# Start-up order of the first expert tile across the tensor, scalar and vector engines in a fused layer-norm, modulation and top-2 MoE kernel

A Trainium2 kernel in raw Bass, reviewed for correctness before it was run.

## The reference

~~~python
import numpy as np
import jax
import jax.numpy as jnp
def _softmax(x, axis=-1):
    return jax.nn.softmax(x, axis=axis)
def _gelu(x):
    return jax.nn.gelu(x, approximate=True)
def _silu(x):
    return jax.nn.silu(x)
def _sigmoid(x):
    return jax.nn.sigmoid(x)
def _layernorm(x, axis=-1, eps=1e-05):
    m = jnp.mean(x, axis=axis, keepdims=True)
    v = jnp.var(x, axis=axis, keepdims=True)
    return (x - m) / jnp.sqrt(v + eps)
def _scatter_add(tgt, idx, src, axis=0):
    return tgt.at[idx].add(src)
def _segment_sum(src, seg, n):
    return jax.ops.segment_sum(src, seg, n)
kernel_name = 'mk_cond_seq_d1_seqx_r4_0988b1'
def setup_inputs(seed: int=0):
    np.random.seed(seed)
    _w = jnp.asarray
    def _rec_inputs():
        import jax
        import jax.numpy as jnp
        _rk = jax.random.key(seed)
        x = -0.0002928 + 1 * jax.random.normal(jax.random.fold_in(_rk, 1), (8, 512, 256), jnp.float32)
        _lenS = 512 - jax.random.randint(jax.random.fold_in(_rk, 7), (8,), 0, max(1, 512 // 4) + 1, jnp.int32)
        _lenS2 = 512 - jax.random.randint(jax.random.fold_in(_rk, 8), (8,), 0, max(1, 512 // 4) + 1, jnp.int32)
        itok_B_6_14 = jax.random.randint(jax.random.fold_in(_rk, 11), (8,), 6, 15, jnp.int32)
        return (x, itok_B_6_14)
    x, itok_B_6_14 = _rec_inputs()
    def _L0_cond_setup():
        import jax, jax.numpy as jnp
        import numpy as np
        D = 256
        E = 8
        FF = 1024
        TOPK = 2
        S = 32
        SE = 64
        SH = 128
        B, T = (2, 512)
        def _forward(x, subject_ids, ln_g, ln_b, subj_emb, hyp_w1, hyp_b1, hyp_w2, hyp_b2, sty_w1, sty_b1, sty_w2, sty_b2, router_w, exp_w1, exp_b1, exp_w2, exp_b2):
            mu = x.mean(-1, keepdims=True)
            var = x.var(-1, keepdims=True)
            h = (x - mu) * jax.lax.rsqrt(var + 1e-05) * ln_g + ln_b
            m_t = h.mean(1, keepdims=True)
            v_t = h.var(1, keepdims=True)
            h_norm = (h - m_t) * jax.lax.rsqrt(v_t + 1e-08)
            se = subj_emb[subject_ids]
            hyp = jax.nn.relu(se @ hyp_w1 + hyp_b1) @ hyp_w2 + hyp_b2
            sty = jax.nn.relu(hyp @ sty_w1 + sty_b1) @ sty_w2 + sty_b2
            gamma, beta = jnp.split(sty, 2, axis=-1)
            gamma = jax.nn.softplus(gamma) + 1e-08
            h = h_norm * gamma[:, None, :] + beta[:, None, :]
            h_flat = h.reshape(-1, D)
            probs = jax.nn.softmax(h_flat @ router_w, axis=-1)
            gates, idx = jax.lax.top_k(probs, TOPK)
            gates = gates / gates.sum(-1, keepdims=True)
            N = h_flat.shape[0]
            combine = jnp.zeros((N, E), h_flat.dtype).at[jnp.arange(N)[:, None], idx].add(gates)
            hid = jax.nn.relu(jnp.einsum('nd,edf->nef', h_flat, exp_w1) + exp_b1)
            eout = jnp.einsum('nef,efd->ned', hid, exp_w2) + exp_b2
            y = jnp.einsum('ned,ne->nd', eout, combine)
            return x + y.reshape(x.shape)
        key = jax.random.key(seed)
        ks = jax.random.split(key, 16)
        n = lambda k, sh, s=0.02: jax.random.normal(k, sh, dtype=jnp.float32) * s
        return {'x': jax.random.normal(ks[0], (B, T, D), dtype=jnp.float32), 'subject_ids': jax.random.randint(ks[1], (B,), 0, S), 'ln_g': jnp.ones((D,), jnp.float32), 'ln_b': jnp.zeros((D,), jnp.float32), 'subj_emb': n(ks[2], (S, SE)), 'hyp_w1': n(ks[3], (SE, SH), 1.0 / np.sqrt(SE)), 'hyp_b1': jnp.zeros((SH,), jnp.float32), 'hyp_w2': n(ks[4], (SH, SH), 1.0 / np.sqrt(SH)), 'hyp_b2': jnp.zeros((SH,), jnp.float32), 'sty_w1': n(ks[5], (SH, SH // 2), 1.0 / np.sqrt(SH)), 'sty_b1': jnp.zeros((SH // 2,), jnp.float32), 'sty_w2': n(ks[6], (SH // 2, 2 * D), 1.0 / np.sqrt(SH // 2)), 'sty_b2': jnp.zeros((2 * D,), jnp.float32), 'router_w': n(ks[7], (D, E), 1.0 / np.sqrt(D)), 'exp_w1': n(ks[8], (E, D, FF), 1.0 / np.sqrt(D)), 'exp_b1': jnp.zeros((E, FF), jnp.float32), 'exp_w2': n(ks[9], (E, FF, D), 1.0 / np.sqrt(FF)), 'exp_b2': jnp.zeros((E, D), jnp.float32)}
    _L0_cond_all = _L0_cond_setup()
    _L0_cond_in = {k: v for k, v in _L0_cond_all.items() if k in ('ln_g', 'ln_b', 'subj_emb', 'hyp_w1', 'hyp_b1', 'hyp_w2', 'hyp_b2', 'sty_w1', 'sty_b1', 'sty_w2', 'sty_b2', 'router_w', 'exp_w1', 'exp_b1', 'exp_w2', 'exp_b2')}
    del _L0_cond_all
    return {'x': x, 'itok_B_6_14': itok_B_6_14, 'L0_cond_ln_g': _L0_cond_in['ln_g'], 'L0_cond_ln_b': _L0_cond_in['ln_b'], 'L0_cond_subj_emb': _L0_cond_in['subj_emb'], 'L0_cond_hyp_w1': _L0_cond_in['hyp_w1'], 'L0_cond_hyp_b1': _L0_cond_in['hyp_b1'], 'L0_cond_hyp_w2': _L0_cond_in['hyp_w2'], 'L0_cond_hyp_b2': _L0_cond_in['hyp_b2'], 'L0_cond_sty_w1': _L0_cond_in['sty_w1'], 'L0_cond_sty_b1': _L0_cond_in['sty_b1'], 'L0_cond_sty_w2': _L0_cond_in['sty_w2'], 'L0_cond_sty_b2': _L0_cond_in['sty_b2'], 'L0_cond_router_w': _L0_cond_in['router_w'], 'L0_cond_exp_w1': _L0_cond_in['exp_w1'], 'L0_cond_exp_b1': _L0_cond_in['exp_b1'], 'L0_cond_exp_w2': _L0_cond_in['exp_w2'], 'L0_cond_exp_b2': _L0_cond_in['exp_b2']}
def reference(x, itok_B_6_14, L0_cond_ln_g, L0_cond_ln_b, L0_cond_subj_emb, L0_cond_hyp_w1, L0_cond_hyp_b1, L0_cond_hyp_w2, L0_cond_hyp_b2, L0_cond_sty_w1, L0_cond_sty_b1, L0_cond_sty_w2, L0_cond_sty_b2, L0_cond_router_w, L0_cond_exp_w1, L0_cond_exp_b1, L0_cond_exp_w2, L0_cond_exp_b2):
    import jax
    import jax.numpy as jnp
    def _L0_cond_ref(x, subject_ids, ln_g, ln_b, subj_emb, hyp_w1, hyp_b1, hyp_w2, hyp_b2, sty_w1, sty_b1, sty_w2, sty_b2, router_w, exp_w1, exp_b1, exp_w2, exp_b2):
        import jax, jax.numpy as jnp
        import numpy as np
        D = 256
        E = 8
        FF = 1024
        TOPK = 2
        S = 32
        SE = 64
        SH = 128
        B, T = (2, 512)
        def _forward(x, subject_ids, ln_g, ln_b, subj_emb, hyp_w1, hyp_b1, hyp_w2, hyp_b2, sty_w1, sty_b1, sty_w2, sty_b2, router_w, exp_w1, exp_b1, exp_w2, exp_b2):
            mu = x.mean(-1, keepdims=True)
            var = x.var(-1, keepdims=True)
            h = (x - mu) * jax.lax.rsqrt(var + 1e-05) * ln_g + ln_b
            m_t = h.mean(1, keepdims=True)
            v_t = h.var(1, keepdims=True)
            h_norm = (h - m_t) * jax.lax.rsqrt(v_t + 1e-08)
            se = subj_emb[subject_ids]
            hyp = jax.nn.relu(se @ hyp_w1 + hyp_b1) @ hyp_w2 + hyp_b2
            sty = jax.nn.relu(hyp @ sty_w1 + sty_b1) @ sty_w2 + sty_b2
            gamma, beta = jnp.split(sty, 2, axis=-1)
            gamma = jax.nn.softplus(gamma) + 1e-08
            h = h_norm * gamma[:, None, :] + beta[:, None, :]
            h_flat = h.reshape(-1, D)
            probs = jax.nn.softmax(h_flat @ router_w, axis=-1)
            gates, idx = jax.lax.top_k(probs, TOPK)
            gates = gates / gates.sum(-1, keepdims=True)
            N = h_flat.shape[0]
            combine = jnp.zeros((N, E), h_flat.dtype).at[jnp.arange(N)[:, None], idx].add(gates)
            hid = jax.nn.relu(jnp.einsum('nd,edf->nef', h_flat, exp_w1) + exp_b1)
            eout = jnp.einsum('nef,efd->ned', hid, exp_w2) + exp_b2
            y = jnp.einsum('ned,ne->nd', eout, combine)
            return x + y.reshape(x.shape)
        return _forward(x, subject_ids, ln_g, ln_b, subj_emb, hyp_w1, hyp_b1, hyp_w2, hyp_b2, sty_w1, sty_b1, sty_w2, sty_b2, router_w, exp_w1, exp_b1, exp_w2, exp_b2)
    x = _L0_cond_ref(x, itok_B_6_14, L0_cond_ln_g, L0_cond_ln_b, L0_cond_subj_emb, L0_cond_hyp_w1, L0_cond_hyp_b1, L0_cond_hyp_w2, L0_cond_hyp_b2, L0_cond_sty_w1, L0_cond_sty_b1, L0_cond_sty_w2, L0_cond_sty_b2, L0_cond_router_w, L0_cond_exp_w1, L0_cond_exp_b1, L0_cond_exp_w2, L0_cond_exp_b2)
    return x
_drawn_inputs = setup_inputs
def setup_inputs(seed=0):
    import zlib
    import numpy as np
    out = dict(_drawn_inputs(seed))
    spreads = {'L0_cond_ln_g': (1.0, 0.2),
     'L0_cond_ln_b': (0.0, 0.1),
     'L0_cond_hyp_b1': (0.0, 0.1),
     'L0_cond_hyp_b2': (0.0, 0.1),
     'L0_cond_sty_b1': (0.0, 0.1),
     'L0_cond_sty_b2': (0.0, 0.1),
     'L0_cond_exp_b1': (0.0, 0.1),
     'L0_cond_exp_b2': (0.0, 0.1)}
    factors = {}
    for name, (base, spread) in spreads.items():
        noise = np.random.default_rng([zlib.crc32(name.encode()), seed]).standard_normal(out[name].shape)
        drawn = base * np.exp(spread * noise) if base else spread * noise
        out[name] = jnp.asarray(drawn.astype(out[name].dtype))
    for name, factor in factors.items():
        out[name] = (out[name] * factor).astype(out[name].dtype)
    return out
~~~

## The kernel before

This version passed the check below.

Parts that the change does not touch are left out, as marked.

~~~python
from contextlib import ExitStack
import concourse.bass as bass
from concourse import mybir
F32 = mybir.dt.float32
F16 = mybir.dt.float16
I32 = mybir.dt.int32
ALU = mybir.AluOpType
ACT = mybir.ActivationFunctionType
AX_X = mybir.AxisListType.X
P = 128
B, T, D = 8, 512, 256
E, FF = 8, 1024
NSUBJ, SE, SH = 32, 64, 128
N = B * T
KD = D // P
FC = FF // P
JB = T // P
NJ = N // P
NBLK = E * NJ
NH = NBLK // P
TILES = (2 * N + E * (P - 1)) // P
ROWS = N + P + 8
HROW = D + E
WSCALE = 64.0
LN_EPS, T_EPS = 1e-5, 1e-8
UNIT = 2 * FF
UNITS = 2 * E
NSTAGE = 4
VEC_ROWS = 75
V_LNG, V_LNB, V_HB1, V_HB2, V_SB1, V_SB2 = 64, 66, 68, 69, 70, 71
C_ID, C_SLOT, C_NEGT, C_SLOTCOL, C_Q, C_DJ, C_DESC, C_TOK2, C_T128 = 0, 128, 256, 328, 400, 401, 405, 413, 415
C_END = C_T128 + 72
def moe_kernel(nc, x, ids, ln_g, ln_b, subj_emb, hyp_w1, hyp_b1, hyp_w2, hyp_b2, sty_w1, sty_b1,
               sty_w2, sty_b2, router_w, exp_w1, exp_b1, exp_w2, exp_b2, consts, consts16, out):
    h_dram = nc.dram_tensor("h_rows", (ROWS, HROW), F32).ap()
# ... lines 36 to 43 left out
    with ExitStack() as ctx:
        def sb(name, shape, dt=F32):
            return ctx.enter_context(nc.sbuf_tensor(name, shape, dt))
        def sem(name):
            return ctx.enter_context(nc.semaphore(name))
# ... lines 49 to 111 left out
        banks = [ctx.enter_context(nc.psum_tensor(f"bank{i}", [P, 512], F32)) for i in range(8)]
# ... lines 113 to 151 left out
        s_wsc, s_wlast = sem("last_weights_scaled"), sem("last_w_lo_ready")
        s_et = sem("tile_experts_ready")
        s_step, s_tab, s_tok = sem("slot_steps_ready"), sem("slot_table_done"), sem("slot_tokens_ready")
        s_gh = [sem(f"rows_gathered{i}") for i in range(2)]
# ... lines 156 to 293 left out
                scatter(t - 2, t % 2)
                gather(t + 3, 1 - t % 2)
            with gp.Fori(4, TILES - 5, 2) as i:
                for par in range(2):
                    scatter(i + par - 2, par)
                    gather(i + par + 3, 1 - par)
            for t in range(TILES - 5, TILES + 2):
                scatter(t - 2, (t - 2) % 2)
                if t + 3 < TILES:
                    gather(t + 3, (t + 3) % 2)
            gp.wait_ge(s_sc, 16 * TILES)
        @block.scalar
        def _(act):
            def style_softplus():
                act.wait_ge(s_small_v, 10)
                nc.scalar.activation(sp[:, 2, :], sp[:, 1, :], ACT.Exp).then_inc(s_small_a, 1)
                act.wait_ge(s_small_v, 11)
                nc.scalar.activation(sp[:, 4, :], sp[:, 3, :], ACT.Ln).then_inc(s_small_a, 1)
            def deviation(b, par):
                act.wait_ge(s_lnv, b + 1)
                nc.scalar.activation(lnv[:, par, 1, :], lnv[:, par, 0, :], ACT.Sqrt).then_inc(s_sd, 1)
            def normalise(b, par):
                act.wait_ge(s_nrm, b + 1)
                if not (isinstance(b, int) and b < 2):
                    act.wait_ge(s_tr, b - 1)
                for j in range(JB):
                    ins = nc.scalar.activation(xn[:, par, j * D:(j + 1) * D], xs[:, par, j * D:(j + 1) * D], ACT.Identity,
                                               bias=lnv[:, par, 3, j:j + 1], scale=lnv[:, par, 2, j:j + 1])
                ins.then_inc(s_xn, 1)
            def affine(b, par):
                act.wait_ge(s_tr, b + 1)
                if not (isinstance(b, int) and b < 2):
                    act.wait_ge(s_log, b - 1)
                for k in range(KD):
                    ins = nc.scalar.activation(hT[:, par, k * T:(k + 1) * T], bk_T[k][:, :], ACT.Identity,
                                               bias=vcol[:, V_LNB + k:V_LNB + k + 1], scale=vcol[:, V_LNG + k:V_LNG + k + 1])
                ins.then_inc(s_hT, 1)
            def time_deviation(b, par):
                act.wait_ge(s_tst, b + 1)
                nc.scalar.activation(tnv[:, par, 1, :], tnv[:, par, 0, :], ACT.Sqrt).then_inc(s_tsd, 1)
            def rows(b, par):
                act.wait_ge(s_back, b + 1)
                if not (isinstance(b, int) and b < 2):
                    act.wait_ge(s_hst[par], (b - par) * 8)
                for g in range(2):
                    ins = nc.scalar.activation(hrow[:, par, g * 512:(g + 1) * 512], bk_back[g][:, :], ACT.Copy)
                ins.then_inc(s_hrow, 1)
            def w_hi(g, slot):
                act.wait_ge(s_w[slot], 16 * g + 16)
                nc.scalar.activation(whi[:, bass.ds(g * (NSTAGE * UNIT) + slot * UNIT, UNIT)], stage[:, slot, :],
                                     ACT.Copy, scale=WSCALE).then_inc(s_whi, 1)
            deviation(0, 0)
            normalise(0, 0)
            deviation(1, 1)
            act.wait_ge(s_small_v, 1)
            affine(0, 0)
            normalise(1, 1)
            style_softplus()
            w_hi(0, 0)
            w_hi(0, 1)
            with act.Fori(1, B // 2) as g:
                for par in range(2):
                    b = g * 2 + par
                    time_deviation(b - 2, par)
                    affine(b - 1, 1 - par)
                    w_hi(g - 1 + par, 2 - 2 * par)
                    deviation(b, par)
                    normalise(b, par)
                    w_hi(g - 1 + par, 3 - 2 * par)
                    rows(b - 2, par)
            time_deviation(B - 2, 0)
            affine(B - 1, 1)
            time_deviation(B - 1, 1)
            rows(B - 2, 0)
            def router_exp(part, a, b):
                act.wait_ge(s_d, part + 1)
                nc.scalar.activation(ex[:, a:b], d1[:, a:b], ACT.Exp).then_inc(s_exp, 1)
            def last_weights(u):
                w_hi(u // NSTAGE, u % NSTAGE)
                at = stage[:, u % NSTAGE, :]
                nc.scalar.activation(at, at, ACT.Copy, scale=WSCALE).then_inc(s_wsc, 1)
            router_exp(0, 0, (B - 2) * JB * E)
            last_weights(UNITS - 2)
            rows(B - 1, 1)
            router_exp(1, (B - 2) * JB * E, NJ * E)
            last_weights(UNITS - 1)
            def relu(t, half, b1_t):
                act.wait_ge(s_hm, 2 * t + half + 1)
                for c in range(4 * half, 4 * half + 4):
                    ins = nc.scalar.activation(hid32[:, c * P:(c + 1) * P], bk_hid[half][:, (c - 4 * half) * P:(c - 4 * half + 1) * P],
                                               ACT.Relu, bias=vcol[:, bass.ds(b1_t * FC + c, 1)], scale=1.0 / WSCALE)
                ins.then_inc(s_relu, 1)
            def tile_hi(t, par):
                act.wait_ge(s_gt, t + 1)
                nc.scalar.activation(hThi[:, par, :], bk_g[:, 0:D], ACT.Copy).then_inc(s_hi, 1)
            def gate_y(t, par):
                act.wait_ge(s_ys, t + 1)
                if not (isinstance(t, int) and t < 2):
                    act.wait_ge(s_sc, t * 16 - 16)
                nc.scalar.activation(yout[:, par, :], ysum[:, par, :], ACT.Copy, scale=gates[:, bass.ds(t, 1)]).then_inc(s_yo, 1)
            act.wait_ge(s_et, 1)
            def step(t, par, e):
                relu(t, 0, e)
                if not (isinstance(t, int) and t + 1 == TILES):
                    tile_hi(t + 1, 1 - par)
                if not (isinstance(t, int) and t < 2):
                    gate_y(t - 2, par)
                relu(t, 1, e)
            tile_hi(0, 0)
            es = experts(act, 0)
            for t in range(4):
                step(t, t % 2, es[2 + t])
            with act.Fori(4, TILES - 3, 4) as i:
                es = experts(act, i)
                for q in range(4):
                    step(i + q, q % 2, es[2 + q])
            es = experts(act, TILES - 3)
            for t in range(TILES - 3, TILES):
                step(t, t % 2, es[t - TILES + 5])
            for t in range(TILES, TILES + 2):
                gate_y(t - 2, t % 2)
        @block.tensor
        def _(pe):
            pe.wait_ge(s_cst, 16)
            def transposes(b, par):
                pe.wait_ge(s_xn, b + 1)
                if not (isinstance(b, int) and b == 0):
                    pe.wait_ge(s_hT, b)
                for k in range(KD):
                    for j in range(JB):
                        ins = nc.tensor.transpose(bk_T[k][:, j * P:(j + 1) * P], xn[:, par, j * D + k * P:j * D + (k + 1) * P], ident)
                ins.then_inc(s_tr, 1)
            def back(b, par):
                pe.wait_ge(s_h2, b + 1)
                if not (isinstance(b, int) and b == 0):
                    pe.wait_ge(s_hrow, b)
                for j in range(JB):
                    for k in range(KD):
                        at = (j % 2) * D + k * P
                        ins = nc.tensor.transpose(bk_back[j // 2][:, at:at + P], hT[:, par, k * T + j * P:k * T + (j + 1) * P], ident)
                ins.then_inc(s_back, 1)
                if not (isinstance(b, int) and b < 2):
                    pe.wait_ge(s_lgc, b - 1)
                for j in range(JB):
                    for k in range(KD):
                        ins = nc.tensor.matmul(bk_log[par][:, j * E:(j + 1) * E], hT[:, par, k * T + j * P:k * T + (j + 1) * P],
                                               rw[:, k * E:(k + 1) * E], start=(k == 0), stop=(k == KD - 1))
                ins.then_inc(s_log, 1)
            transposes(0, 0)
            pe.wait_ge(s_par, 16 * 12)
            nc.tensor.transpose(bk_small[:, 0:VEC_ROWS], vrows[0:VEC_ROWS, :], ident[0:VEC_ROWS, 0:VEC_ROWS]).then_inc(s_small_pe, 1)
            pe.wait_ge(s_se, 16)
            nc.tensor.transpose(bk_cnt[0:SE, 0:B], se[:, :], ident[0:B, 0:B]).then_inc(s_small_pe, 1)
            pe.wait_ge(s_small_v, 2)
            nc.tensor.matmul(bk_small[:, 0:B], hw1[:, :], sT[0:SE, 0, :], start=True, stop=True).then_inc(s_small_pe, 1)
            pe.wait_ge(s_small_v, 3)
            nc.tensor.matmul(bk_cnt[:, 0:B], hw2[:, :], sT[:, 1, :], start=True, stop=True).then_inc(s_small_pe, 1)
            pe.wait_ge(s_small_v, 4)
            nc.tensor.matmul(bk_small[0:SH // 2, 0:B], sw1[:, :], sT[:, 2, :], start=True, stop=True).then_inc(s_small_pe, 1)
            pe.wait_ge(s_small_v, 5)
            for c in range(4):
                ins = nc.tensor.matmul(bk_cnt[:, c * B:(c + 1) * B], sw2[:, c * P:(c + 1) * P], sT[0:SH // 2, 3, :], start=True, stop=True)
            ins.then_inc(s_small_pe, 1)
            transposes(1, 1)
            back(0, 0)
            transposes(2, 0)
            back(1, 1)
            with pe.Fori(3, B - 1, 2) as i:
                transposes(i, 1)
                back(i - 1, 0)
                transposes(i + 1, 0)
                back(i, 1)
            transposes(B - 1, 1)
            back(B - 2, 0)
            back(B - 1, 1)
            pe.wait_ge(s_cst16, 16)
            pe.wait_ge(s_sel, 2)
            nc.tensor.matmul(bk_cnt[:, 0:NBLK], ones16, selh[:, 1:NBLK + 1], start=True, stop=True).then_inc(s_cnt, 1)
            pe.wait_ge(s_ds, 1)
            for h in range(NH):
                ins = nc.tensor.matmul(bk_small[:, h * P:(h + 1) * P], dsel[:, h * P:(h + 1) * P], upto, start=True, stop=True)
            ins.then_inc(s_dp, 1)
            def slot_table(t, par):
                if isinstance(t, int) and t < 3:
                    pe.wait_ge(s_step, t + 1)
                    if t > 0:
                        pe.wait_ge(s_tok, t)
                for h in range(NH):
                    ins = nc.tensor.matmul(bk_tab[:, 0:P + 2], step16[:, par, h, :], table[:, h, :], start=(h == 0), stop=(h == NH - 1))
                ins.then_inc(s_tab, 1)
            def tile_transpose(t, par):
                if isinstance(t, int):
                    pe.wait_ge(s_gh[par], 16 * (t // 2 + 1))
                else:
                    pe.wait_ge(s_gh[par], (t - par) * 8 + 16)
                for k in range(KD):
                    ins = nc.tensor.transpose(bk_g[:, k * P:(k + 1) * P], hg[:, par, k * P:(k + 1) * P], ident)
                ins.then_inc(s_gt, 1)
            def products(half, t, par, e, ty, par_y, e_y):
                yhalf = 1 - half
                if t is not None and half == 0:
                    pe.wait_ge(s_lo, t + 1)
                if t is None or not (isinstance(t, int) and t == 0):
                    pe.wait_ge(s_split, 2 * t + half - 1 if t is not None else 2 * ty + yhalf + 1)
                for i in range(4):
                    if t is not None:
                        c = 4 * half + i
                        o = bk_hid[half][:, i * P:(i + 1) * P]
                        n = 0
                        for w, parts in ((whi_bytes, (hThi, hTlo)), (wlo_bytes, (hThi,))):
                            for k in range(KD):
                                lhs = weights(w, e, k * FF + c * P, P)
                                for h in parts:
                                    hid_ins = nc.tensor.matmul(o, lhs, h[:, par, k * P:(k + 1) * P], start=(n == 0), stop=(n == 3 * KD - 1))
                                    n += 1
                    if ty is not None:
                        c = 4 * yhalf + i
                        n = 3 * c
                        for h, ws in ((hidhi, (whi_bytes, wlo_bytes)), (hidlo, (whi_bytes,))):
                            for w in ws:
                                y_ins = nc.tensor.matmul(bk_y[par_y][:, 0:D], h[:, par_y, c * P:(c + 1) * P],
                                                         weights(w, e_y, UNIT + c * D, D),
                                                         start=(n == 0), stop=(n == 3 * FC - 1))
                                n += 1
                if t is not None:
                    hid_ins.then_inc(s_hm, 1)
                if ty is not None:
                    y_ins.then_inc(s_ym, 1)
            for t in range(3):
                slot_table(t, t % 2)
            pe.wait_ge(s_et, 1)
            pe.wait_ge(s_whi, UNITS)
            for slot in range(NSTAGE):
                pe.wait_ge(s_wlo[slot], len(range(slot, UNITS - 2, NSTAGE)))
            pe.wait_ge(s_wlast, 2)
            def step(t, par, es):
                def tile(u):
                    return None if isinstance(u, int) and not 0 <= u < TILES else u
                products(0, tile(t), par, es[2], tile(t - 2), par, es[0])
                if tile(t + 1) is not None:
                    tile_transpose(t + 1, 1 - par)
                if tile(t + 3) is not None:
                    slot_table(t + 3, 1 - par)
                products(1, tile(t), par, es[2], tile(t - 1), 1 - par, es[1])
            tile_transpose(0, 0)
            es = experts(pe, 0)
            for t in range(4):
                step(t, t % 2, es[t:t + 3])
            with pe.Fori(4, TILES - 3, 4) as i:
                es = experts(pe, i)
                for q in range(4):
                    step(i + q, q % 2, es[q:q + 3])
            es = experts(pe, TILES - 3)
            for t in range(TILES - 3, TILES + 1):
                step(t, t % 2, es[t - TILES + 3:][:3])
            products(0, None, 0, None, TILES - 1, 0, es[4])
        @block.vector
        def _(ve):
            links = [0]
            def link(ins):
                links[0] += 1
                ins.then_inc(s_v, 1)
                ve.wait_ge(s_v, links[0])
            V = nc.vector
            link(V.memset(selh[:, 0:1], 0.0))
            link(V.memset(start[:, 0:1], 0.0))
            gam_v = gam[:, :].rearrange("p (k b) -> p b k", k=KD)
            bet_v = bet[:, :].rearrange("p (k b) -> p b k", k=KD)
            s_vb = s_dv
            def token_stats(b, par, at):
                if isinstance(b, int):
                    ve.wait_ge(s_x[par], b // 2 * 16 + 16)
                else:
                    ve.wait_ge(s_x[par], (b - par) * 8 + 16)
                for j in range(JB):
                    ins = V.bn_stats(bns[:, j, :], xs[:, par, j * D:(j + 1) * D])
                ins.then_inc(s_vb, 1)
                ve.wait_ge(s_vb, at + 1)
                ve.memset(held_ve[:, :], 0.0)
                for j in range(JB):
                    ins = V.bn_aggr(mv[:, par, j, :], bns[:, j, :])
                ins.then_inc(s_vb, 1)
                ve.wait_ge(s_vb, at + 2)
                V.tensor_scalar(lnv[:, par, 0, :], mv[:, par, :, 1], LN_EPS, None, ALU.add).then_inc(s_lnv, 1)
            def token_norm(b, par, at):
                ve.wait_ge(s_sd, b + 1)
                V.reciprocal(lnv[:, par, 2, :], lnv[:, par, 1, :]).then_inc(s_vb, 1)
                ve.wait_ge(s_vb, at + 1)
                V.scalar_tensor_tensor(out=lnv[:, par, 3, :], in0=mv[:, par, :, 0], scalar=-1.0, in1=lnv[:, par, 2, :],
                                       op0=ALU.mult, op1=ALU.mult).then_inc(s_nrm, 1)
            def time_stats(b, par, at):
                ve.wait_ge(s_hT, b + 1)
                for k in range(KD):
                    ins = V.bn_stats(tns[:, k, :], hT[:, par, k * T:(k + 1) * T])
                ins.then_inc(s_vb, 1)
                ve.wait_ge(s_vb, at + 1)
                ve.memset(held_ve[:, :], 0.0)
                for k in range(KD):
                    ins = V.bn_aggr(tmv[:, par, k, :], tns[:, k, :])
                ins.then_inc(s_vb, 1)
                ve.wait_ge(s_vb, at + 2)
                V.tensor_scalar(tnv[:, par, 0, :], tmv[:, par, :, 1], T_EPS, None, ALU.add).then_inc(s_tst, 1)
            def modulation(b, par, at):
                ve.wait_ge(s_tsd, b + 1)
                V.reciprocal(tnv[:, par, 2, :], tnv[:, par, 1, :]).then_inc(s_vb, 1)
                ve.wait_ge(s_vb, at + 1)
                g_b = gam_v[:, bass.ds(b, 1), :].rearrange("p b k -> p (b k)")
                e_b = bet_v[:, bass.ds(b, 1), :].rearrange("p b k -> p (b k)")
                V.tensor_tensor(tnv[:, par, 3, :], tnv[:, par, 2, :], g_b, ALU.mult).then_inc(s_vb, 1)
                ve.wait_ge(s_vb, at + 2)
                V.tensor_tensor(tnv[:, par, 4, :], tmv[:, par, :, 0], tnv[:, par, 3, :], ALU.mult).then_inc(s_vb, 1)
                ve.wait_ge(s_vb, at + 3)
                V.tensor_tensor(tnv[:, par, 5, :], e_b, tnv[:, par, 4, :], ALU.subtract).then_inc(s_mc, 1)
            def copy_logits(b, par):
                ve.wait_ge(s_log, b + 1)
                V.tensor_copy(lg[:, bass.ds(b * JB * E, JB * E)], bk_log[par][:, 0:JB * E]).then_inc(s_lgc, 1)
            L = 8
            token_stats(0, 0, 0)
            token_norm(0, 0, 2)
            token_stats(1, 1, 3)
            ve.wait_ge(s_small_pe, 1)
            V.tensor_copy(vcol[:, :], bk_small[:, 0:VEC_ROWS]).then_inc(s_small_v, 1)
            token_norm(1, 1, 5)
            ve.wait_ge(s_small_pe, 2)
            V.tensor_copy(sT[0:SE, 0, :], bk_cnt[0:SE, 0:B]).then_inc(s_small_v, 1)
            ve.wait_ge(s_small_v, 2)
            ve.wait_ge(s_small_pe, 3)
            V.tensor_scalar(sT[:, 1, :], bk_small[:, 0:B], vcol[:, V_HB1:V_HB1 + 1], 0.0, ALU.add, ALU.max).then_inc(s_small_v, 1)
            ve.wait_ge(s_small_pe, 4)
            V.tensor_scalar(sT[:, 2, :], bk_cnt[:, 0:B], vcol[:, V_HB2:V_HB2 + 1], None, ALU.add).then_inc(s_small_v, 1)
            ve.wait_ge(s_small_pe, 5)
            V.tensor_scalar(sT[0:SH // 2, 3, :], bk_small[0:SH // 2, 0:B], vcol[0:SH // 2, V_SB1:V_SB1 + 1], 0.0, ALU.add, ALU.max).then_inc(s_small_v, 1)
            ve.wait_ge(s_small_pe, 6)
            for c in range(4):
                dst = (gam, bet)[c // 2][:, (c % 2) * B:(c % 2 + 1) * B]
                V.tensor_scalar(dst, bk_cnt[:, c * B:(c + 1) * B], vcol[:, V_SB2 + c:V_SB2 + c + 1], None, ALU.add).then_inc(s_small_v, 1)
            ve.wait_ge(s_small_v, 9)
            link(V.scalar_tensor_tensor(out=sp[:, 0, :], in0=gam[:, :], scalar=-1.0, in1=gam[:, :], op0=ALU.mult, op1=ALU.min))
            V.tensor_scalar(sp[:, 1, :], sp[:, 0, :], 0.0, None, ALU.min).then_inc(s_small_v, 1)
            time_stats(0, 0, 6)
            ve.wait_ge(s_small_a, 1)
            V.tensor_scalar(sp[:, 3, :], sp[:, 2, :], 1.0, None, ALU.add).then_inc(s_small_v, 1)
            ve.wait_ge(s_small_v, 11)
            link(V.tensor_scalar(sp[:, 0, :], sp[:, 3, :], -1.0, None, ALU.add))
            link(V.tensor_scalar(sp[:, 1, :], sp[:, 0, :], 0.0, None, ALU.is_equal))
# ... lines 639 to 698 left out
                link(V.reciprocal(m8[:, 5, j0:j1], m8[:, 4, j0:j1]))
                link(V.tensor_tensor(ex3, ex3, over(5), ALU.mult))
                link(V.tensor_tensor(tm_, ex_, d2_, ALU.mult))
                link(V.tensor_reduce(m8[:, 6, j0:j1], tm3, AX_X, ALU.add))
                link(V.reciprocal(m8[:, 7, j0:j1], m8[:, 6, j0:j1]))
                V.tensor_tensor(oh13, tm3, over(7), ALU.mult).then_inc(s_comb, 1)
            ve.wait_ge(s_init[0], 16 * (B // 2))
            ve.wait_ge(s_lgc, B - 2)
            select(0, 0, (B - 2) * JB)
            copy_logits(B - 2, 0)
            copy_logits(B - 1, 1)
            ve.wait_ge(s_lgc, B)
            ve.wait_ge(s_init[1], 16 * (B // 2))
            select(1, (B - 2) * JB, NJ)
            ve.wait_ge(s_cnt, 1)
            cnt = bk_cnt[:, 0:NBLK]
            link(V.tensor_tensor_scan(csum[:, :], ones[:, :], cnt, 0.0, ALU.mult, ALU.add))
            link(V.tensor_reduce(ne[:, 0, :], cnt.rearrange("p (e j) -> p e j", e=E), AX_X, ALU.add))
            link(V.tensor_scalar(nei[:, 0, :], ne[:, 0, :], float(P - 1), None, ALU.add))
            link(V.tensor_single_scalar(nei[:, 1, :], nei[:, 0, :], -P, ALU.bitwise_and))
            link(V.tensor_copy(ne[:, 1, :], nei[:, 1, :]))
            link(V.tensor_tensor_scan(ne[:, 2, :], ones[:, 0:E], ne[:, 1, :], 0.0, ALU.mult, ALU.add))
            link(V.tensor_tensor(ne[:, 3, :], ne[:, 2, :], ne[:, 1, :], ALU.subtract))
            link(V.tensor_tensor(ne[:, 4, :], csum[:, :].rearrange("p (e j) -> p e j", e=E)[:, :, NJ - 1], ne[:, 0, :], ALU.subtract))
            link(V.tensor_tensor(ne[:, 5, :], ne[:, 3, :], ne[:, 4, :], ALU.subtract))
            link(V.tensor_tensor(dstart[:, :], csum[:, :], cnt, ALU.subtract))
            link(V.tensor_tensor(start[:, 1:NBLK + 1].rearrange("p (e j) -> p e j", e=E), dstart[:, :].rearrange("p (e j) -> p e j", e=E),
                                 ne[:, 5, :].unsqueeze(2).broadcast_to([P, E, NJ]), ALU.add))
            link(V.tensor_tensor(dstart[:, :], start[:, 1:NBLK + 1], start[:, 0:NBLK], ALU.subtract))
            for h in range(NH):
                V.tensor_tensor_reduce(tm[:, 0:P], start[:, 1 + h * P:1 + (h + 1) * P], ident, 1.0, 0.0, ALU.mult, ALU.add,
                                       stcol[:, h:h + 1])
                ins = V.tensor_tensor_reduce(tm[:, P:2 * P], dstart[:, h * P:(h + 1) * P], ident, 1.0, 0.0, ALU.mult, ALU.add,
                                             stcol[:, NH + h:NH + h + 1])
                link(ins)
            ve.wait_ge(s_dp, 1)
            for h in range(NH):
                V.tensor_scalar(table[:, h, 0:P], bk_small[:, h * P:(h + 1) * P], stcol[:, NH + h:NH + h + 1], None, ALU.add)
                link(V.tensor_copy(table[:, h, P:P + 2], cst[:, C_DJ + 2 * h:C_DJ + 2 * h + 2]))
            def slot_steps(t, par):
                for h in range(NH):
                    ins = V.tensor_scalar(step16[:, par, h, :], slotrow, stcol[:, h:h + 1], cst[:, bass.ds(t + C_NEGT, 1)],
                                          ALU.subtract, ALU.is_ge)
                ins.then_inc(s_step, 1)
            def tokens_compare(t, par):
                ve.wait_ge(s_tab, t + 1)
                V.tensor_scalar(junk, bk_tab[:, 0:P], cst[:, bass.ds(t + C_SLOTCOL, 1)], None, ALU.is_le).then_inc(s_dv, 1)
                V.tensor_tensor_reduce(rj[:, :], bk_tab[:, P:P + 2], cst[:, C_TOK2:C_TOK2 + 2], 1.0, 0.0,
                                       ALU.mult, ALU.add, rt[:, par, 1:2]).then_inc(s_dv, 1)
            def tokens_count(par, done):
                ve.wait_ge(s_dv, done)
                V.tensor_reduce(rt[:, par, 0:1], junk, AX_X, ALU.add).then_inc(s_dv, 1)
            def tokens_place(par, done):
                ve.wait_ge(s_dv, done)
                V.tensor_scalar(rt[:, par, 2:3], rt[:, par, 0:1], float(P), qcol, ALU.is_ge, ALU.mult)
                V.scalar_tensor_tensor(out=rt[:, par, 3:4], in0=rt[:, par, 0:1], scalar=float(JB), in1=rt[:, par, 1:2],
                                       op0=ALU.mult, op1=ALU.add).then_inc(s_dv, 1)
            def tokens_index(t, par, done):
                if isinstance(t, int) and t == 2:
                    ve.wait_ge(s_gh[par], 16)
                ve.wait_ge(s_dv, done)
                V.tensor_tensor(idxg[par][:, :], rt[:, par, 2:3], rt[:, par, 3:4], ALU.add)
                V.tensor_tensor(tok[:, bass.ds(t, 1)], rt[:, par, 2:3], rt[:, par, 3:4], ALU.add).then_inc(s_tok, 1)
            def gate(t, par, e):
                V.tensor_copy(gates[:, bass.ds(t, 1)], hg[:, par, bass.ds(e + D, 1)]).then_inc(s_gate, 1)
            def tile_lo(t, par):
                ve.wait_ge(s_hi, t + 1)
                V.tensor_tensor(hTlo[:, par, :], bk_g[:, 0:D], hThi[:, par, :], ALU.subtract).then_inc(s_lo, 1)
            def split_hi(t, par, half):
                ve.wait_ge(s_relu, 2 * t + half + 1)
                a, b = half * 512, half * 512 + 512
                V.tensor_copy(hidhi[:, par, a:b], hid32[:, a:b]).then_inc(s_dv, 1)
            def split_lo(par, half, done):
                a, b = half * 512, half * 512 + 512
                ve.wait_ge(s_dv, done)
                V.tensor_tensor(hidlo[:, par, a:b], hid32[:, a:b], hidhi[:, par, a:b], ALU.subtract).then_inc(s_split, 1)
            def bias_y(t, par, e):
                ve.wait_ge(s_ym, 2 * t + 2)
                V.scalar_tensor_tensor(out=ysum[:, par, :], in0=bk_y[par][:, 0:D], scalar=1.0 / WSCALE,
                                       in1=b2row[:, bass.ds(e * D, D)], op0=ALU.mult, op1=ALU.add).then_inc(s_ys, 1)
            def tile_experts():
                t128 = cst[:, C_T128:C_T128 + 72].unsqueeze(2).broadcast_to([P, 72, E])
                ge3 = ge[:, :].rearrange("p (t e) -> p t e", e=E)
                link(V.tensor_tensor(ge3, t128, ne[:, 3, :].unsqueeze(1).broadcast_to([P, 72, E]), ALU.is_ge))
                link(V.tensor_reduce(tm[:, 0:72], ge3, AX_X, ALU.add))
                link(V.memset(etile[:, :], 0))
                V.tensor_scalar(etile[:, 2:74], tm[:, 0:72], -1.0, None, ALU.add).then_inc(s_et, 1)
            at = vb_end
            slot_steps(0, 0)
            slot_steps(1, 1)
            for t in range(3):
                tokens_compare(t, t % 2)
                tokens_count(t % 2, at + 2)
                tokens_place(t % 2, at + 3)
                tokens_index(t, t % 2, at + 4)
                at += 4
                if t < 2:
                    slot_steps(t + 2, t % 2)
                if t == 0:
                    tile_experts()
            tile_lo(0, 0)
            ve.wait_ge(s_b2, 16)
            def step(t, par, at, e, e_y):
                def tile(u):
                    return not isinstance(u, int) or 0 <= u < TILES
                other, tokens = 1 - par, tile(t + 3)
                gate(t, par, e)
                if tile(t - 2):
                    bias_y(t - 2, par, e_y)
                if tile(t + 4):
                    slot_steps(t + 4, par)
                split_hi(t, par, 0)
                if tokens:
                    tokens_compare(t + 3, other)
                split_lo(par, 0, at + 1)
                if tile(t + 1):
                    tile_lo(t + 1, other)
                n = 1
                if tokens:
                    tokens_count(other, at + 3)
                    n = 4
                split_hi(t, par, 1)
                if tokens:
                    tokens_place(other, at + 4)
                split_lo(par, 1, at + n + 1)
                if tokens:
                    tokens_index(t + 3, other, at + 6)
                return 6 if tokens else 2
            base = at
            es = experts(ve, 0)
            LT = step(0, 0, base, es[2], None)
            for t in range(1, 4):
                step(t, t % 2, t * LT + base, es[2 + t], es[t])
            with ve.Fori(4, TILES - 7, 4) as i:
                es = experts(ve, i)
                for q in range(4):
                    step(i + q, q % 2, (i + q) * LT + base, es[2 + q], es[q])
            at = (TILES - 7) * LT + base
            for t in range(TILES - 7, TILES):
                q = (t - TILES + 7) % 4
                if q == 0:
                    es = experts(ve, t)
                at += step(t, t % 2, at, es[2 + q], es[q])
            bias_y(TILES - 2, 1, es[3])
            bias_y(TILES - 1, 0, es[4])
def constants():
    import numpy as np
    c = np.zeros((P, C_END), np.float32)
    q = np.arange(P)
    c[:, C_ID:C_ID + P] = np.eye(P)
    c[:, C_SLOT:C_SLOT + P] = q
    t = np.arange(72)
    c[:, C_NEGT:C_NEGT + 72] = -P * t
    c[:, C_SLOTCOL:C_SLOTCOL + 72] = P * t + q[:, None]
    c[:, C_Q] = q
    pair = np.arange(NBLK)
    for i, v in enumerate((pair % NJ // JB, pair % JB)):
        step = np.diff(v, prepend=0)
        for h in range(NH):
            c[:, C_DJ + 2 * h + i] = step[h * P:(h + 1) * P]
    c[:, C_DESC:C_DESC + E] = E - np.arange(E)
    c[:, C_TOK2] = T
    c[:, C_TOK2 + 1] = 1
    c[:, C_T128:C_T128 + 72] = P * t
    c16 = np.ones((P, 2 * P), np.float16)
    c16[:, 0:P] = q[:, None] <= q
    return c, c16
_INS = ["x", "itok_B_6_14"] + ["L0_cond_" + n for n in (
    "ln_g", "ln_b", "subj_emb", "hyp_w1", "hyp_b1", "hyp_w2", "hyp_b2", "sty_w1", "sty_b1", "sty_w2", "sty_b2",
    "router_w", "exp_w1", "exp_b1", "exp_w2", "exp_b2")]
def kernel(**inputs):
    import numpy as np
    import concourse.bacc as bacc
    from concourse.bass_utils import run_bass_kernel_spmd
    nc = bacc.Bacc("TRN2", target_bir_lowering=False, num_devices=1)
    arrays, args = {}, []
    named = [(n, np.ascontiguousarray(inputs[n])) for n in _INS] + list(zip(("consts", "consts16"), constants()))
    for name, a in named:
        arrays[f"in_{name}"] = a
        args.append(nc.dram_tensor(f"in_{name}", a.shape, mybir.dt.from_np(a.dtype), kind="ExternalInput").ap())
    args.append(nc.dram_tensor("out_rows", (ROWS, D), F32, kind="ExternalOutput").ap())
    moe_kernel(nc, *args)
    r = run_bass_kernel_spmd(nc, [arrays], core_ids=[0])
    return r.results[0]["out_rows"][:N].reshape(B, T, D)
~~~

## The change

The change starts the first gathered tile earlier. The tensor engine transposes tile 0 as soon as its rows arrive, between the second and third slot tables, and no longer waits for the weights and the expert table first. The scalar engine makes the high half of tile 0 before it waits for the expert table, and the vector engine makes the low half after the second round of token indices. The first products can then begin as soon as the weights are ready.

~~~diff
--- before.py
+++ after.py
@@ -390,17 +390,17 @@
                 act.wait_ge(s_ys, t + 1)
                 if not (isinstance(t, int) and t < 2):
                     act.wait_ge(s_sc, t * 16 - 16)
                 nc.scalar.activation(yout[:, par, :], ysum[:, par, :], ACT.Copy, scale=gates[:, bass.ds(t, 1)]).then_inc(s_yo, 1)
-            act.wait_ge(s_et, 1)
             def step(t, par, e):
                 relu(t, 0, e)
                 if not (isinstance(t, int) and t + 1 == TILES):
                     tile_hi(t + 1, 1 - par)
                 if not (isinstance(t, int) and t < 2):
                     gate_y(t - 2, par)
                 relu(t, 1, e)
             tile_hi(0, 0)
+            act.wait_ge(s_et, 1)
             es = experts(act, 0)
             for t in range(4):
                 step(t, t % 2, es[2 + t])
             with act.Fori(4, TILES - 3, 4) as i:
@@ -518,11 +518,12 @@
                 if t is not None:
                     hid_ins.then_inc(s_hm, 1)
                 if ty is not None:
                     y_ins.then_inc(s_ym, 1)
-            for t in range(3):
-                slot_table(t, t % 2)
-            pe.wait_ge(s_et, 1)
+            slot_table(0, 0)
+            slot_table(1, 1)
+            tile_transpose(0, 0)
+            slot_table(2, 0)
             pe.wait_ge(s_whi, UNITS)
             for slot in range(NSTAGE):
                 pe.wait_ge(s_wlo[slot], len(range(slot, UNITS - 2, NSTAGE)))
             pe.wait_ge(s_wlast, 2)
@@ -534,9 +535,9 @@
                     tile_transpose(t + 1, 1 - par)
                 if tile(t + 3) is not None:
                     slot_table(t + 3, 1 - par)
                 products(1, tile(t), par, es[2], tile(t - 1), 1 - par, es[1])
-            tile_transpose(0, 0)
+            pe.wait_ge(s_et, 1)
             es = experts(pe, 0)
             for t in range(4):
                 step(t, t % 2, es[t:t + 3])
             with pe.Fori(4, TILES - 3, 4) as i:
@@ -795,9 +796,10 @@
                 if t < 2:
                     slot_steps(t + 2, t % 2)
                 if t == 0:
                     tile_experts()
-            tile_lo(0, 0)
+                if t == 1:
+                    tile_lo(0, 0)
             ve.wait_ge(s_b2, 16)
             def step(t, par, at, e, e_y):
                 def tile(u):
                     return not isinstance(u, int) or 0 <= u < TILES
~~~

## The check

The check is the build for the chip, then a run in the instruction-level simulator with its race detector on. The run must end, and the outputs must be finite and agree with the reference within bounds. The ways it can end:

A. it passes
B. a data race: two accesses to the same memory (SBUF, PSUM or DRAM) that nothing orders, a PSUM bank conflict among them
C. a semaphore race: a wait that different increments can meet, or an increment or clear that is not ordered with a wait and can change what the wait sees
D. deadlock or hang: instructions wait on each other for ever, whether the build finds the cycle, the simulator stops, or the run times out
E. NaN or inf turns up in an output or on the way
F. wrong values: finite, but they differ from the reference by more than the check allows
G. a read of memory that was never written or still holds another tile's data, or an access out of bounds
H. the build refuses the kernel: no space, an operand or instruction that the hardware rules do not allow, or a check of the builder such as low-precision accumulation
I. the chip stops the program with an error

## The review, before the run

**Progress.** `tile_lo(0, 0)` now sits in the vector loop after `t == 1`, so each wait behind it was traced for a cycle.
- It needs `s_hi` 1, which comes from ACT `tile_hi(0, 0)`. That needs `s_gt` 1, from PE `tile_transpose(0, 0)`, which needs `s_gh[0]` 16 from gather 0.
- Gather 0 needs the index of tile 0 (`s_tok` 1), which the vector engine produced at t = 0.
- PE reaches the transpose after `slot_table(1, 1)`, which needs `s_step` 2 and `s_tok` 1. Both come before the vector engine blocks.
- `slot_table(2, 0)` needs `s_step` 3 and `s_tok` 2, also given before `tile_lo(0, 0)`.
- `s_et` is raised at t = 0, so the later ACT and PE waits on it are met.

No cycle shows. The gpsimd gather code is not shown, but before the change it already had to deliver gather 0 ahead of `tokens_index(2)`.

**Counts.** `s_lo`, `s_hi`, `s_gt` and `s_tab` get the same increments in the same order. `tile_lo` does not touch `s_dv`, so the `at` arithmetic holds.

**`bk_g`.** PE overwrites it in `tile_transpose(1, 1)` only after `pe.wait_ge(s_lo, t + 1)` with t = 0. That covers the reads by `tile_lo(0)` and, through `s_hi`, by `tile_hi(0)`. Any phase-one use of that bank ends before the gather, because the gathered rows depend on every stored h row.

**`step16`.** `slot_steps(3, 1)` comes after `s_tab` 2 and before `tile_lo(0, 0)`, so `s_lo` 1 still covers it for `slot_table(3, 1)`. `slot_steps(4, 0)` comes after `tokens_compare(2)` has waited for `s_tab` 3.

**`hThi`, `etile`, weights.** Products still follow the waits on `s_whi`, `s_wlo`, `s_wlast` and `s_et`. Any aliasing of `hThi` lies in omitted lines. The ordering of `tile_hi(0)` after `s_wlast` through PE is gone, which deserves less trust but is not shown to matter.

**`bk_tab`, the place that deserves the least trust.** There is one table bank, with no parity index: every `slot_table` writes `bk_tab[:, 0:P + 2]`. The vector engine reads it in both instructions of `tokens_compare`. PE must not write table n+1 before `tokens_compare(n)` has read table n.

For n+1 = 1 and 2 this is explicit: `pe.wait_ge(s_tok, t)`. From table 3 on, the guard `if isinstance(t, int) and t < 3` drops every wait, and the order comes from elsewhere in `step`.

In steady state, step t waits for `s_lo` t+1. `tile_lo(t)` is issued in vector step t−1, after `tokens_compare(t + 2)`. The `s_split` wait gives the same order.

Step 0 has only `s_lo`, because `products` skips `s_split` when t is 0. In the old code `s_lo` 1 came after the whole three-trip loop, so it implied that `tokens_compare(2)` was done. In the new code it is raised after trip 1 and implies only `tokens_compare(1)`.

The PE waits between `slot_table(2, 0)` and `slot_table(3, 1)` are now:
- the weight semaphores;
- `s_et` 1, raised at trip 0;
- `s_lo` 1, raised after trip 1;
- `s_gh[1]` 16, where gather 1 needs the index from trip 1.

None of these follows the vector engine's reads of table 2. The matmuls of `slot_table(3, 1)` therefore write `bk_tab` with nothing ordering them after `tokens_compare(2, 0)`. The vector wait on `s_tab` 3 orders only the other direction.

By time, 24 matmuls of `products` and a transpose stand in between, so the values would probably survive. The accesses are still unordered, on one PSUM bank and its quadrants. The Trainium skill's PSUM page says the hardware does not arbitrate this and requires semaphore guarding by bank and quadrant. A race detector should report the PE write against the vector read.

**Numerics.** The arithmetic is unchanged.

Chances: A 9%, B 81%, C 3%, D 3%, E 0.5%, F 1.5%, G 1%, H 0.5%, I 0.5%.

Forecast: B

## The result

The version failed with a data race.

~~~text
PsumBankConflict: PSUM bank conflict (core 0): PE WRITE(bank5) and the earlier DVE READ(bank5) both use PSUM bank 5, partitions 0-31, and nothing orders them: the earlier instruction is DVE instruction #318 and engine PE is only synchronized with DVE instructions through #316. Two engines may not access one 2048-byte PSUM bank within the same 32-partition quadrant at the same time, reads included and whether or not their bytes overlap (here partitions 0-127 on DVE and 0-127 on PE): the bank is one single-ported RAM per partition and the hardware does not arbitrate. On trn2 the NEFF runs to completion and NRT reports TRAINIUM_NC_ERROR_TYPE_PSUM_COLLISION (NRT_EXEC_COMPLETED_WITH_ERR, code 1004), a colliding read can return corrupted data and a colliding Activation or DVE write is mostly dropped; measured for every pairing of a PE write, an Activation read or write and a DVE read or write in one block, clean across quadrants and across banks. Order the two with a semaphore wait, or put them on different banks. (neuron-cc's scheduler fences such pairs, in a pass concourse does not run; Tile serializes the accesses to each PSUM bank.)
Prior Instruction I-4224 : DVE TENSOR_TENSOR_REDUCE out=[dt.float32@rj_set:[[2, 128], [1, 2]], dt.float32@rt_set+1:[[8, 128], [1, 1]]] in=[dt.float32@bank5_set+128:[[512, 128], [1, 2]], dt.float32@cst_set+413:[[487, 128], [1, 2]], 0, 1] isa_opcode=174 verify=True op_name=TENSOR_TENSOR_REDUCE rd1_en=True subdim=0 shape=CustomDveShape.TTSS imm2=0.0 row=1 perf_max=0 stateful=False 
Current Instruction I-1761 :  PE Matmult out=[dt.float32@bank5_set:[[512, 128], [1, 130]]] in=[dt.float16@table_set:[[260, 128], [1, 130]], dt.float16@xn_set+2304:[[4096, 128], [1, 128]]] start_tensor_calc=True stop_tensor_calc=False tile_size=(128, 128) tile_position=(0, 0) 
~~~

## The repair

A later version passed the same check. Against the failing version:

~~~diff
--- before.py
+++ after.py
@@ -468,19 +468,19 @@
             back(B - 1, 1)
             pe.wait_ge(s_cst16, 16)
             pe.wait_ge(s_sel, 2)
             nc.tensor.matmul(bk_cnt[:, 0:NBLK], ones16, selh[:, 1:NBLK + 1], start=True, stop=True).then_inc(s_cnt, 1)
             pe.wait_ge(s_ds, 1)
             for h in range(NH):
                 ins = nc.tensor.matmul(bk_small[:, h * P:(h + 1) * P], dsel[:, h * P:(h + 1) * P], upto, start=True, stop=True)
             ins.then_inc(s_dp, 1)
             def slot_table(t, par):
-                if isinstance(t, int) and t < 3:
+                if isinstance(t, int) and t < 4:
                     pe.wait_ge(s_step, t + 1)
                     if t > 0:
                         pe.wait_ge(s_tok, t)
                 for h in range(NH):
                     ins = nc.tensor.matmul(bk_tab[:, 0:P + 2], step16[:, par, h, :], table[:, h, :], start=(h == 0), stop=(h == NH - 1))
                 ins.then_inc(s_tab, 1)
             def tile_transpose(t, par):
                 if isinstance(t, int):
                     pe.wait_ge(s_gh[par], 16 * (t // 2 + 1))
~~~

## Why

**The fault.** `slot_table` has a single output bank: every call writes `bk_tab[:, 0:P + 2]`. Both instructions of `tokens_compare` read it. Table n+1 must therefore not be written before `tokens_compare(n)` has read table n.

For tables 1 and 2 the code says so with `pe.wait_ge(s_tok, t)`. From table 3 on, `if isinstance(t, int) and t < 3:` drops both waits, and the order must come from the waits of `products`.

For table 3, written in PE `step(0, ...)`, only one such wait could serve. `products(0, 0, ...)` skips `s_split` for t = 0, which leaves `pe.wait_ge(s_lo, t + 1)`, that is `s_lo` 1.

In the passing version `tile_lo(0, 0)` stood after the three-trip loop. `s_lo` 1 then implied that `tokens_compare(2, 0)` was finished, so an operand wait also protected the bank. The change moved that call to `if t == 1:`. Now `s_lo` 1 comes before trip 2 and says nothing about its reads.

The other PE waits on the way do not help. `s_et` is raised in trip 0. Gather 1, behind `s_gh[1]`, needs the index from trip 1; its code is omitted, but the tool's limit at #316 shows that it carries no later order. The weight semaphores concern weights.

**The message.** The earlier access is a TENSOR_TENSOR_REDUCE reading columns 128–129 of bank 5 into `rt_set+1`. That is `rt[:, par, 1:2]` with par 0, the second read of `tokens_compare`. The later access is a matmul of 130 columns with start set and stop clear, which is h = 0 of a `slot_table`.

Counting vector compute instructions back from #318 in trip 2:
- #318 is the reduce.
- #317 is the `is_le` compare.
- #316 is the subtract of `tile_lo(0, 0)`, which raises `s_lo` to 1.

This assumes that waits carry no numbers. It matches "only synchronized with DVE instructions through #316". The pair is then table 3 against the read of table 2.

**The repair.** `t < 4` brings the explicit waits to table 3. The line that cures the fault is `pe.wait_ge(s_tok, t)` with t = 3. `s_tok` 3 comes from `tokens_index(2, 0, ...)`. That call waits for `s_dv` at `at + 4`, and so follows count and place, which follow both `s_dv` increments of `tokens_compare(2, 0)`. Both reads are complete by then. This is real order, not a silenced check.

The same condition also adds `s_step` 4. `slot_steps(3, 1)` precedes `tile_lo(0, 0)` on the vector engine, so `s_lo` 1 already implied it, and it plays no part in the cure.

Table 4 needs no such wait. Before it, PE waits for `s_lo` 2, and `tile_lo(1)` is issued in vector step 0 after `tokens_compare(3, ...)`.

The new wait closes no cycle. Vector trip 2 needs `s_tab` 3 and `s_gh[0]` 16, both due before PE reaches table 3, and the repaired version passed.

The moved `s_et` waits and the early `tile_transpose(0, 0)` have no part in the race. By the code, moving the vector call alone would have opened it (not run). Putting `tile_lo(0, 0)` back after the loop should also close it (not run).

**Not settled.** The definitions of `bk_tab` and `step16` are in omitted lines, so bank 5 and `xn_set+2304` are matched by shape only. No run shows whether the two accesses would meet in time, or what the added wait costs.

## On a chip

It could do harm: the Trainium skill's PSUM page says that two engines in one bank and quadrant at once raise an error (status 1004) and that a colliding read mostly returns wrong data, which here could corrupt token indices. By the code, 24 product matmuls and the tile 1 transposes stand between `s_lo` 1 and the write, while the vector engine has two short reads to do, so an actual overlap may be rare; no chip run is shown.

## The review in hindsight

The review named the fault, the pair of accesses and the letter. The deciding step was to ask, for the single-buffered `bk_tab`, what orders each table write after the previous read once `if isinstance(t, int) and t < 3` stops the explicit waits. It then treated step 0 apart from the steady state, because `products` skips `s_split` there, and compared what `s_lo` 1 implied before and after: "it is raised after trip 1 and implies only `tokens_compare(1)`". Listing the remaining PE waits, with the trip behind each of those that the vector loop feeds, closed the other routes. The tool's limit at #316 fits that account. It also held its progress check and its race check apart, so the finding that no cycle exists did not pass for proof of order. No real flaw shows.

## What to carry to other kernels

When an instruction that raises a semaphore is moved earlier, list everything its waiters relied on besides its own result; on an in-order engine its waiters may also have leaned on the compute instructions issued before it (not on DMAs that the engine started, whose completion it does not show). Check the hand-over between explicit prologue waits and the implied order of the steady state, because the first trip often skips a wait that later trips have. For a PSUM bank without double buffering, find for each rewrite the semaphore that follows the last read.
